# A change to a kernel

A Trainium2 kernel in Tile. Each change is traced through the code before it is run; then its result is given, and at the end why.

## The inputs

From the reference program:

~~~python
kernel_name = 'mk_recurrent_d2_jaxref_r4_4890a3'
~~~

The reference program's inputs, by name, type and shape:

~~~text
L0_attn_x: float32 [4, 1024, 512]
L0_attn_Wqkv: float32 [512, 1536]
L0_attn_bqkv: float32 [1536]
L0_attn_Wout: float32 [512, 512]
L0_attn_bout: float32 [512]
L0_attn_slopes: float32 [16]
L0_ffn_w_fc: float32 [2048, 512]
L0_ffn_w_proj: float32 [512, 2048]
L1_attn_wq: float32 [512, 512]
L1_attn_wk: float32 [512, 512]
L1_attn_wv: float32 [512, 512]
L1_attn_wo: float32 [512, 512]
L1_ffn_wq_gate: int32 [1408, 512]
L1_ffn_s_gate: float32 [1408]
L1_ffn_wq_up: int32 [1408, 512]
L1_ffn_s_up: float32 [1408]
L1_ffn_wq_down: int32 [512, 1408]
L1_ffn_s_down: float32 [512]
~~~

## The kernel

This version passes the check below. Parts that the changes do not touch are left out, as marked.

~~~python
import math
from collections import deque
from contextlib import ExitStack
import numpy as np
import concourse.bass as bass
import concourse.tile as tile
from concourse import mybir
from concourse.masks import make_identity
from concourse._compat import with_exitstack
F32 = mybir.dt.float32
F32R = mybir.dt.float32r
I32 = mybir.dt.int32
AF = mybir.ActivationFunctionType
ALU = mybir.AluOpType
AX = mybir.AxisListType
P = 128
B, N, D = 4, 1024, 512
NT = B * N
H, HD = 16, 32
KD = D // P
NTILE = NT // P
BLK = 512
TPB = BLK // P
NBLK = NT // BLK
FF0 = 2048
FF1 = 1408
NH1 = FF1 // P
QEPS = 1e-6
@with_exitstack
def kernel_body(ctx, tc, ins, out):
    nc = tc.nc
    PSUM = bass.MemoryType.PSUM
    const = ctx.enter_context(tc.tile_pool(name="const", bufs=1))
    dram = ctx.enter_context(tc.tile_pool(name="dram", bufs=1, space=bass.MemoryType.DRAM))
    x_t = ins["x"].rearrange("(t p) d -> t p d", p=P)
    out_t = out.rearrange("(t p) d -> t p d", p=P)
    psum = None
    def big(name):
        return psum.tile([P, 2, 512], F32, tag="big", name=name)
    def acc(name):
        return psum.tile([P, 512], F32, tag="acc", name=name)
    def tr(name):
        return psum.tile([P, 4, P], F32, tag="tr", name=name)
    x1 = dram.tile([NT, D], F32, tag="x1", name="x1")
    x1_t = x1.rearrange("(t p) d -> t p d", p=P)
    s0 = dram.tile([NT, D], F32, tag="s0", name="s0")
    s0_t = s0.rearrange("(t p) d -> t p d", p=P)
    ident = const.tile([P, P], F32, tag="ident", name="ident")
    make_identity(nc, ident)
    ones = const.tile([P, P], F32, tag="ones", name="ones")
    nc.vector.memset(ones, 1.0)
    eps5 = const.tile([P, 1], F32, tag="eps5", name="eps5")
    nc.vector.memset(eps5, 1e-5)
    eps6 = const.tile([P, 1], F32, tag="eps6", name="eps6")
    nc.vector.memset(eps6, 1e-6)
    onesr = const.tile([P, P], F32R, tag="onesr", name="onesr")
    nc.vector.tensor_copy(onesr, ones)
    xpool = ctx.enter_context(tc.tile_pool(name="xn", bufs=2, reuse_waits="tile"))
    def xpair(name):
        return [xpool.tile([P, KD, BLK], F32, tag=f"xp{n}", name=f"{name}_{n}") for n in range(2)]
    layer0 = ctx.enter_context(ExitStack())
    st0 = [const.tile([P, TPB, 4], F32, tag=f"st0_{i}", name=f"st0_{i}") for i in range(NBLK)]
    st1 = const.tile([P, NTILE, 2], F32, tag="st1", name="st1")
    shift = const.tile([P, NTILE], F32, tag="shift", name="shift")
    one_i = const.tile([P, TPB], I32, tag="one_i", name="one_i")
    nc.vector.memset(one_i, 1)
    xnT_d = [dram.tile([KD, P, N], F32, tag=f"xnT{b}", name=f"xnT_d{b}") for b in range(B)]
    def moments(pool, src, dst, name):
        n = src.shape[1] // 512
        bs = pool.tile([P, n, 6], F32, tag=f"bs{n}", name=f"bs_{name}")
        for c in range(n):
            nc.vector.bn_stats(bs[:, c, :], src[:, c * 512 : (c + 1) * 512])
        nc.vector.bn_aggr(dst, bs.rearrange("p c s -> p (c s)"))
    def inv_std(v, eps):
        nc.scalar.activation(v, v, AF.Sqrt, bias=eps)
        nc.vector.reciprocal(v, v)
    def root(v, eps, pool, name):
        n = v.shape[1]
        w = pool.tile([P, 3, n], F32, tag="rw", name=f"rw_{name}")
        bits = pool.tile([P, n], I32, tag="rb", name=f"rb_{name}")
# ... lines 81 to 85 left out
        for it in range(4):
# ... lines 87 to 90 left out
            y = to
    def transpose_to(dst, src, name, on_scalar):
        t = tr(f"tr_{name}")
        for k in range(4):
            nc.tensor.transpose(t[:, k, :], src[:, k * P : (k + 1) * P], ident)
        if on_scalar:
            nc.scalar.copy(dst, t)
        else:
            nc.vector.tensor_copy(dst, t)
    NH0 = FF0 // P
    f0w = layer0.enter_context(tc.tile_pool(name="f0w", bufs=1, reuse_waits="tile"))
    f0s = layer0.enter_context(tc.tile_pool(name="f0s", bufs=2, reuse_waits="tile"))
    wfc = [f0w.tile([P, FF0], F32R, tag=f"wfc{k}", name=f"wfc{k}") for k in range(KD)]
    wpj0 = 10
    wpj = [f0w.tile([P, D], F32R, tag=f"wpj{c}", name=f"wpj{c}") for c in range(wpj0)]
# ... lines 106 to 112 left out
    gam = {n: f0w.tile([P, 4], F32, tag=f"gam_{n}", name=f"gam_{n}") for n in chunks}
    part0 = {n: f0w.tile([P, NH0], F32, tag=f"part_{n}", name=f"part_{n}") for n in chunks}
    def raw0(n, c, use):
        w = f0s.tile([P, D], F32, tag="raw", name=f"raw_{n}{c}_{use}")
        nc.sync.dma_start(out=w, in_=chunks[n][c])
        return w
    def magnitude(n, c):
        nc.vector.tensor_reduce(
            part0[n][:, c : c + 1], raw0(n, c, 0), AX.X, ALU.add, apply_absolute_value=True
        )
    def thresholds(n):
        tot = tr(f"tot_{n}")[:, 0, :]
        nc.tensor.matmul(tot[:, :NH0], lhsT=ones, rhs=part0[n], start=True, stop=True)
        g = gam[n]
        nc.vector.tensor_reduce(g[:, 0:1], tot[:, :NH0], AX.X, ALU.add)
        nc.vector.tensor_scalar(g[:, 0:1], g[:, 0:1], 1.0 / (FF0 * D), None, ALU.mult)
        nc.vector.tensor_scalar(g[:, 1:2], g[:, 0:1], QEPS, 0.5, ALU.add, ALU.mult)
        nc.vector.tensor_scalar(g[:, 2:3], g[:, 1:2], -1.0, None, ALU.mult)
        nc.vector.tensor_scalar(g[:, 3:4], g[:, 0:1], 0.5, None, ALU.mult)
    def ternary(n, c, dst):
        w = raw0(n, c, 1)
        neg = f0s.tile([P, D], F32, tag="neg", name=f"neg_{n}{c}", bufs=1)
        nc.vector.tensor_scalar(neg, w, gam[n][:, 2:3], None, ALU.is_lt)
        nc.vector.scalar_tensor_tensor(dst, w, gam[n][:, 1:2], neg, ALU.is_gt, ALU.subtract)
# ... lines 137 to 151 left out
    with ExitStack() as es:
        psum = es.enter_context(
            tc.tile_pool(name="psum0", bufs=2, space=PSUM, reuse_waits="tile")
        )
        wp = es.enter_context(tc.tile_pool(name="a0w", bufs=1, reuse_waits="tile"))
        p2 = es.enter_context(tc.tile_pool(name="a0", bufs=2, reuse_waits="tile"))
        xt = {}
        def load_x(blk):
            for i in range(TPB):
                t = blk * TPB + i
                xt[t] = p2.tile([P, D], F32, tag="x", name=f"x0_{t}", bufs=4)
                nc.sync.dma_start(out=xt[t], in_=x_t[t])
        load_x(0)
        wqkv = []
        held = [w.rearrange("p k n -> p (k n)") for j in range(2) for w in xpair(f"wqkv{j}")]
# ... lines 167 to 170 left out
        bqk = wp.tile([P, 8], F32, tag="bqk", name="bqk")
# ... lines 172 to 174 left out
        slb = wp.tile([P, H], F32, tag="slb", name="slb")
        nc.sync.dma_start(out=slb, in_=ins["slopes"].partition_broadcast(P))
        slp = wp.tile([P, 4], F32, tag="slp", name="slp")
        nc.sync.dma_start(out=slp, in_=ins["slopes_p"])
        bdmask = wp.tile([P, P], F32, tag="bdmask", name="bdmask")
        nc.sync.dma_start(out=bdmask, in_=ins["c_bdmask"])
        kj = wp.tile([P, 1], F32, tag="kj", name="kj")
# ... lines 182 to 184 left out
        wout = wp.tile([P, KD, D], F32, tag="wout", name="wout")
        nc.sync.dma_start(out=wout, in_=ins["Wout"].rearrange("(k p) n -> p k n", p=P))
        dec = wp.tile([P, H, P], F32, tag="dec", name="dec")
        qdec = held[0][:, 3 * D :].rearrange("p (g i) -> p g i", i=P)
        kdec = wp.tile([P, H], F32, tag="kdec", name="kdec")
        blkdec = wp.tile([P, 4], F32, tag="blkdec", name="blkdec")
        with tc.tile_pool(name="decw", bufs=1) as dp:
            cst = dp.tile([P, 3, P], F32, tag="cst", name="cst")
# ... lines 193 to 204 left out
        state = [wp.tile([P, TPB + 1, P], F32, tag=f"st{g}", name=f"state{g}") for g in range(4)]
        xnTs, vs, oTs = {}, {}, {}
        def moments0(blk):
            st = st0[blk]
            for i in range(TPB):
                t = blk * TPB + i
                moments(p2, xt[t], st[:, i, 0:2], f"a{t}")
            nc.vector.tensor_copy(st[:, :, 2], st[:, :, 1])
            inv_std(st[:, :, 1], eps5)
            nc.vector.tensor_tensor(st[:, :, 3], st[:, :, 1], st[:, :, 1], ALU.mult)
            nc.vector.tensor_tensor(st[:, :, 3], st[:, :, 3], st[:, :, 2], ALU.mult)
            inv_std(st[:, :, 3], eps6)
            nc.vector.tensor_tensor(st[:, :, 3], st[:, :, 3], st[:, :, 1], ALU.mult)
            xnTs[blk] = p2.tile([P, KD, BLK], F32, tag="xnT", name=f"xnT0_{blk}")
        def turn0(blk, i):
            st = st0[blk]
            t = blk * TPB + i
            xn = p2.tile([P, D], F32, tag="xn", name=f"xn0_{t}")
            nc.vector.tensor_scalar(
                xn, xt.pop(t), st[:, i, 0:1], st[:, i, 1:2], ALU.subtract, ALU.mult
            )
            transpose_to(xnTs[blk][:, :, i * P : (i + 1) * P], xn, f"x0_{t}", True)
        def values(blk, i):
            if i == 0:
                vs[blk] = p2.tile([P, TPB, D], F32, tag="v", name=f"v0_{blk}")
            a = acc(f"v0ps_{blk}_{i}")
            for k in range(KD):
                nc.tensor.matmul(
                    a, lhsT=xnTs[blk][:, k, i * P : (i + 1) * P], rhs=wqkv[k][:, 2 * D : 3 * D],
                    start=(k == 0), stop=(k == KD - 1),
                )
            nc.vector.tensor_tensor(vs[blk][:, i, :], a, vb, ALU.add)
        def output(blk, i):
            a = acc(f"wo0_{blk}_{i}")
            for g in range(4):
                nc.tensor.matmul(
                    a, lhsT=oTs[blk, g][:, i * P : (i + 1) * P], rhs=wout[:, g, :],
                    start=(g == 0), stop=(g == 3),
                )
            s = p2.tile([P, D], F32, tag="s", name=f"s0_{blk}_{i}")
            nc.vector.tensor_tensor(s, a, boutb, ALU.add)
            nc.sync.dma_start(out=s0_t[blk * TPB + i], in_=s)
        def project(blk, g):
            nm = f"{blk}_{g}"
            qT = p2.tile([P, BLK], F32, tag="qT", name=f"qT0_{nm}")
            kT = p2.tile([P, BLK], F32, tag="kT", name=f"kT0_{nm}")
# ... lines 251 to 260 left out
            qd = p2.tile([P, TPB, P], F32, tag="qd", name=f"qd0_{nm}")
# ... lines 262 to 266 left out
        def turn_k(blk, g, kT):
# ... lines 268 to 271 left out
            kd = p2.tile([P, TPB, P], F32, tag="kd", name=f"kd0_{nm}", bufs=1)
# ... lines 273 to 301 left out
        def scores(blk, g, qT, kT):
# ... lines 303 to 313 left out
            for pair in range(2):
                pt = p2.tile([P, 2, TPB, P], F32, tag="pt", name=f"pt0_{nm}_{pair}", bufs=3)
# ... lines 316 to 323 left out
        def outs(blk, g, qd, pts):
# ... lines 325 to 342 left out
            oTs[blk, g] = p2.tile([P, BLK], F32, tag="oT", name=f"oT0_{nm}", bufs=6)
            nc.scalar.copy(oTs[blk, g], o)
        es.enter_context(tc.manual_schedule(engines={mybir.EngineType.PE}))
# ... lines 346 to 355 left out
        for n, (blk, g) in enumerate(steps):
# ... lines 357 to 385 left out
    with ExitStack() as es:
        pp = es.enter_context(
            tc.tile_pool(name="psumf0", bufs=1, space=PSUM, reuse_waits="tile")
        )
        p2 = es.enter_context(tc.tile_pool(name="f0", bufs=2, reuse_waits="tile"))
        def tr0(name):
            return pp.tile([P, KD, P], F32, tag="tr", name=name)
        xparts, hparts, sums, mvs, x1s, xnTp = {}, {}, {}, {}, {}, {}
        xparts[0] = xpair("xp_0")
        for c in range(wpj0, NH0):
            wpj.append(p2.tile([P, D], F32R, tag=f"wpj{c}", name=f"wpj{c}", bufs=1))
        rows = p2.tile([P, D], F32, tag="rows", name="rows", bufs=1)
        def prep_in(blk, i):
# ... lines 399 to 402 left out
            if blk:
                x = p2.tile([P, D], F32, tag="x", name=f"x0f_{t}")
            else:
                x = f0s.tile([P, D], F32, tag="raw", name=f"x0f_{t}")
            nc.sync.dma_start(out=x, in_=x_t[t])
            xq = p2.tile([P, D], F32, tag="xn" if blk == 0 and i % 2 else "xq", name=f"xq_{t}")
# ... lines 409 to 412 left out
        def turn_in(blk, i, xq):
            if blk:
                tp = tr0(f"tr_xq_{blk}_{i}")
            else:
                tp = pp.tile([P, D], F32, tag="pj", name=f"tr_xq_{blk}_{i}", bufs=5)
                tp = tp.rearrange("p (k c) -> p k c", c=P)
            for k in range(KD):
                nc.tensor.transpose(tp[:, k, :], xq[:, k * P : (k + 1) * P], ident)
            hi, lo = [a[:, :, i * P : (i + 1) * P] for a in xparts[blk]]
            nc.scalar.copy(hi.bitcast(F32R), tp)
            nc.vector.tensor_tensor(lo.bitcast(F32R), tp, hi, ALU.subtract)
        before = None
        def hidden(blk, c):
            nonlocal before
            xp = xparts[blk]
            a = pp.tile([P, BLK], F32, tag="fc", name=f"fc_{blk}_{c}", bufs=2)
# ... lines 429 to 434 left out
            h = p2.tile([P, BLK], F32, tag="h", name=f"h_{blk}_{c}", bufs=3)
            nc.scalar.activation(h, a, AF.Gelu, scale=gam["fc"][:, 0:1])
            hp = [
                p2.tile([P, BLK], F32R, tag=f"hp{n}", name=f"hp{n}_{blk}_{c}", bufs=10)
# ... lines 439 to 441 left out
            sq = p2.tile([P, BLK], F32, tag="sq", name=f"sq_{blk}_{c}")
            nc.scalar.activation(sq, h, AF.Square)
            nc.vector.tensor_tensor(hp[1], h, hp[0].bitcast(F32), ALU.subtract)
            if c == 0:
                sums[blk] = p2.tile([P, 2, BLK], F32, tag="sums", name=f"sums_{blk}")
# ... lines 447 to 455 left out
        def stats(blk):
# ... lines 457 to 464 left out
            mv = mvs[blk] = p2.tile([P, 4, TPB], F32, tag="mv", name=f"mv_{blk}")
# ... lines 466 to 473 left out
        ds = {}
        def proj(blk, i, c):
            t = blk * TPB + i
            if c == 0:
                ds[i] = pp.tile([P, D], F32, tag="pj", name=f"pj_{t}", bufs=5)
            for n in range(2):
                nc.tensor.matmul(
                    ds[i], lhsT=hparts[blk, c][n][:, i * P : (i + 1) * P], rhs=wpj[c],
                    start=(c == 0 and n == 0), stop=(c == NH0 - 1 and n == 1),
                )
        def gate(blk, i):
            t = blk * TPB + i
            mv = mvs[blk]
            last = blk == NBLK - 1 and i >= 2
            x = p2.tile([P, D], F32, tag="x" if last else "xr", name=f"x0r_{t}")
            nc.sync.dma_start(out=x, in_=x_t[t])
            s = p2.tile([P, D], F32, tag="xq" if last else "s", name=f"s0_{t}")
            nc.sync.dma_start(out=s, in_=s0_t[t])
            sc = mv[:, 3, i : i + 1]
            y = p2.tile([P, D], F32, tag="y", name=f"y0_{t}")
            nc.vector.scalar_tensor_tensor(y, rows, mv[:, 0, i : i + 1], ds.pop(i), ALU.mult, ALU.add)
            th = x1s[t] = p2.tile([P, D], F32, tag="th", name=f"th0_{t}", bufs=5)
            nc.scalar.activation(th, y, AF.Tanh, scale=sc)
            nc.vector.scalar_tensor_tensor(th, th, 1.0, y, ALU.add, ALU.mult)
            nc.vector.scalar_tensor_tensor(th, th, sc, s, ALU.mult, ALU.mult)
            nc.gpsimd.tensor_tensor(th, th, x, ALU.add)
            nc.sync.dma_start(out=x1_t[t], in_=th)
            moments(p2, th, st1[:, t, :], f"c{t}")
        def norm1(blk):
            ts = slice(blk * TPB, (blk + 1) * TPB)
            root(st1[:, ts, 1], 1e-5, p2, f"n{blk}")
            nc.vector.scalar_tensor_tensor(
                shift[:, ts], st1[:, ts, 0], -1.0, st1[:, ts, 1], ALU.mult, ALU.mult
            )
        def turn_out(blk, i):
            t = blk * TPB + i
            if i == 0:
                xnTp[blk] = p2.tile([P, KD, BLK], F32, tag="xnTp", name=f"xnTp_{blk}", bufs=1)
            xn = p2.tile([P, D], F32, tag="xn", name=f"xn1_{t}")
# ... lines 513 to 525 left out
        es.enter_context(tc.manual_schedule(engines={mybir.EngineType.PE}))
# ... lines 527 to 529 left out
        for g in range(NH0 * NBLK + 2 + 2 * TPB):
# ... lines 531 to 550 left out
            if blk and c % 2 and c < 2 * TPB:
                gate(blk - 1, c // 2)
            if blk and (c == 12 or (blk == NBLK and c == 9)):
                norm1(blk - 1)
            if pending and c % 3 == 0:
                pending()
                pending = None
            if 0 < blk < NBLK and c >= 14:
                turn_out(blk - 1, c - 14)
            if blk >= 2 and c in (0, 2):
                turn_out(blk - 2, 2 + c // 2)
    layer0.close()
    s1 = dram.tile([NT, D], F32, tag="s1", name="s1")
    s1_t = s1.rearrange("(t p) d -> t p d", p=P)
    with ExitStack() as es:
        pp = es.enter_context(
            tc.tile_pool(name="psuma", bufs=1, space=PSUM, reuse_waits="tile")
        )
        w0 = es.enter_context(tc.tile_pool(name="a1w", bufs=1, reuse_waits="tile"))
        wp = es.enter_context(tc.tile_pool(name="a1c", bufs=1, reuse_waits="tile"))
        p2 = es.enter_context(tc.tile_pool(name="a1", bufs=2, reuse_waits="tile"))
        def ring(name):
            return pp.tile([P, 2, 512], F32, tag="ring", name=name, bufs=3)
        def acc1(name):
            return pp.tile([P, 512], F32, tag="acc1", name=name)
        TB = N // P
        QKS = 1.0 / math.sqrt(HD)
        W, xnTs, heads = {}, {}, {}
        def load1(b):
            xnTs[b] = xpair(f"xnT1_{b}")
            for h in range(2):
                load = nc.sync.dma_start(
                    out=xnTs[b][h],
                    in_=xnT_d[b].rearrange("k p n -> p k n")[:, :, h * BLK : (h + 1) * BLK],
                )
                if b:
                    tc.keep_in_program_order(load)
        for n in ("wk", "wq", "wv", "wo"):
            W[n] = w0.tile([P, KD, D], F32, tag=n, name=n)
# ... lines 590 to 594 left out
        cs = w0.tile([P, 2, N], F32, tag="cs", name="cs")
# ... lines 596 to 598 left out
        second = wp.tile([P, 1], F32, tag="second", name="second")
        nc.sync.dma_start(out=second, in_=ins["c_second"])
        partner = []
        for i in range(2):
            m2 = wp.tile([P, TPB, P], F32, tag=f"m2_{i}", name=f"m2_{i}")
            nc.vector.memset(m2, 0.0)
            twice.append(m2)
            rr = wp.tile([P, 512], F32, tag=f"rr_{i}", name=f"rr_{i}")
            nc.vector.memset(rr, 0.0)
            partner.append(rr)
        def cols4(out, lhsT, rhs, start, stop):
            for r0 in range(0, P, HD):
                nc.tensor.matmul(
                    out[r0 : r0 + HD, :], lhsT=lhsT[:, r0 : r0 + HD], rhs=rhs,
                    start=start, stop=stop,
                )
        def late(i):
            t = NTILE - TPB + i
            x = p2.tile([P, D], F32, tag="x", name=f"x1_{t}", bufs=1)
            nc.sync.dma_start(out=x, in_=x1_t[t])
            xn = p2.tile([P, D], F32, tag="xn", name=f"xn1_{t}", bufs=1)
            nc.scalar.activation(
                xn, x, AF.Identity, bias=shift[:, t : t + 1], scale=st1[:, t, 1:2]
            )
            return xn
        def late_turn(i, xn):
            cols = slice((TB - TPB + i) * P, (TB - TPB + i + 1) * P)
            tp = acc1(f"tr_x1_l{i}").rearrange("p (k c) -> p k c", c=P)
            for k in range(KD):
                nc.tensor.transpose(tp[:, k, :], xn[:, k * P : (k + 1) * P], ident)
            xt = p2.tile([P, KD, P], F32, tag="xt", name=f"xt_l{i}", bufs=1)
            nc.scalar.copy(xt, tp)
            nc.sync.dma_start(out=xnT_d[B - 1].rearrange("k p n -> p k n")[:, :, cols], in_=xt)
        def heads_in(b, g, bank):
            nm = f"{b}_{g}"
            v = p2.tile([P, TB, P], F32, tag="v", name=f"v1_{nm}", bufs=3)
            kT = p2.tile([P, N], F32, tag="wkT", name=f"wkT1_{nm}", bufs=3)
            qT = p2.tile([P, N], F32, tag="wqT", name=f"wqT1_{nm}", bufs=3)
            heads[b, g] = v, kT, qT
            def turned(n, dst, half):
# ... lines 639 to 649 left out
                raw = p2.tile([P, 512], F32, tag="raw", name=f"raw_{n}_{nm}_{half}")
# ... lines 651 to 678 left out
            ]
        def total(z, part, kb, n):
            for h in range(4):
                nc.tensor.matmul(
                    z[h * HD : (h + 1) * HD, :], lhsT=ones[:, :HD], rhs=part[:, h, :],
                    start=(kb == 0), stop=(kb == n - 1),
                )
        def divide(u, yr, z):
            b, g, qh = u
            zs = p2.tile([P, 512], F32, tag="zs", name=f"zs_{b}_{g}_{qh}", bufs=1)
            nc.scalar.copy(zs, z)
            yT = p2.tile([P, 512], F32, tag=f"yT{qh}", name=f"yT_{b}_{g}_{qh}", bufs=5 + qh)
            for c in range(TPB):
                cols = slice(c * P, (c + 1) * P)
                nc.vector.reciprocal(zs[:, cols], zs[:, cols])
            nc.gpsimd.tensor_tensor(yT, yr, zs, ALU.mult)
            yTs[b][g, qh] = yT
        def wo_out(b, qh, yT, bank):
            def chain(i):
                a = bank(f"wo1_{b}_{i}")
                c0 = (i % TPB) * P
                for g in range(4):
                    for j in range(2):
                        cols = slice(j * 256, (j + 1) * 256)
                        cols4(
                            a[:, cols], yT[g, qh][:, c0 : c0 + P], W["wo"][:, g, cols],
                            g == 0 and j == 0, g == 3 and j == 1,
                        )
                        if g < 3 or j == 0:
                            yield
                so = p2.tile([P, D], F32, tag="so", name=f"so_{b}_{i}")
                nc.scalar.copy(so, a)
                nc.sync.dma_start(out=s1_t[b * TB + i], in_=so)
                yield
            return [chain(i) for i in range(qh * TPB, (qh + 1) * TPB)]
        spots = 0
        def spread(name):
            nonlocal spots
            spots += 1
            return ring(name)[:, 0, :] if spots % 2 else acc1(name)
        def advance(parts):
            nonlocal chain
            for _ in range(parts):
                if chain is not None:
                    next(chain)
# ... lines 724 to 736 left out
        def turn_max(u):
            tp = acc1(f"tr_m_{u}")
            for i in range(TPB):
                nc.tensor.transpose(tp[:, i * P : (i + 1) * P], twice[u % 2][:, i, :], ident)
            mf = p2.tile([P, 512], F32, tag="mf", name=f"mf_{u}", bufs=1)
            nc.scalar.copy(mf, tp)
            mh = p2.tile([P, 512], F32R, tag="mh", name=f"mh_{u}", bufs=1)
            nc.scalar.copy(mh, mf)
            mTs[u] = p2.tile([P, 512], F32R, tag="mT", name=f"mT_{u}")
            nc.vector.scalar_tensor_tensor(
                mTs[u], mh.bitcast(F32), second, mf, ALU.mult, ALU.add
            )
        def expo(u, kb, pT):
            b, g, qh = units[u]
            _, kT, qT = heads[b, g]
            sks = [ring(f"sk_{u}_{kb}_{pair}") for pair in range(2)]
            for h in range(4):
                r = slice(h * HD, (h + 1) * HD)
                nc.tensor.matmul(
                    sks[h // 2][:, h % 2, :], lhsT=kT[r, kb * P : (kb + 1) * P],
                    rhs=qT[r, qh * 512 : (qh + 1) * 512], start=True, stop=False,
                )
            for h in range(4):
                r = slice(h * HD, h * HD + 2)
                nc.tensor.matmul(
                    sks[h // 2][:, h % 2, :], lhsT=onesr[r, :], rhs=mTs[u][r, :],
                    start=False, stop=True,
                )
            for pair in range(2):
                nc.scalar.activation(
                    pT[:, 2 * pair : 2 * pair + 2, :], sks[pair], AF.Exp, scale=QKS
                )
        def weigh(u, kb, pT, y):
            v = heads[units[u][0], units[u][1]][0]
            for h in range(4):
                r = slice(h * HD, (h + 1) * HD)
                nc.tensor.matmul(
                    y[r, :], lhsT=v[:, kb, r], rhs=pT[:, h, :],
                    start=(kb == 0), stop=(kb == TB - 1),
                )
        es.enter_context(tc.manual_schedule(engines={mybir.EngineType.PE}))
        units = [(b, g, qh) for b in range(B) for g in range(4) for qh in range(2)]
        nu, LAG = len(units), TB + 2
        yTs = {b: {} for b in range(B)}
        chain = None
        for c in heads_in(0, 0, spread):
            chain = c
            advance(8)
        must, spare = deque(), deque()
        mx, mTs, pTs, ys, parts, lates, soon = {}, {}, {}, {}, {}, {}, {}
        for s in range(TB * nu + LAG + 1):
            e = s - LAG
            if s % (2 * TB) == 0 and s < TB * nu:
                assert not must
                n = s // (2 * TB) + 1
# ... lines 792 to 808 left out
            if s < TB * nu:
                u, j = divmod(s, TB)
                if j == 0:
                    mx[u] = p2.tile([P, TPB, 4, 2], F32, tag="mx", name=f"mx_{u}")
                for pair in range(2):
                    top(u, j, pair, mx[u])
                if j == TB - 1:
                    m2 = twice[u % 2].rearrange("p q (h c) -> p q h c", c=HD)
                    for c in range(2):
                        nc.vector.tensor_reduce(m2[:, :, :, c], mx[u], AX.X, ALU.max, negate=True)
                    del mx[u]
            if 1 <= e <= TB * nu:
                u, kb = divmod(e - 1, TB)
                if kb == 0:
                    ys[u] = pp.tile([P, 512], F32, tag="y", name=f"y_{u}")
                weigh(u, kb, pTs[e - 1], ys[u])
                if u == nu - 1:
                    if kb == 0:
                        z_last = acc1("z_last")
                    total(z_last, pTs[e - 1], kb, TB)
                pTs.pop(e - 2, None)
                if kb == TB - 1:
                    yr = p2.tile([P, 512], F32, tag="yr", name=f"yr_{u}", bufs=1)
                    nc.scalar.copy(yr, ys[u])
                    ys[u] = yr
                    if u == nu - 1:
                        divide(units[u], yr, z_last)
            held = 0
            if s % TB == 0 and 0 < s <= TB * nu:
                turn_max(s // TB - 1)
            elif s % TB == 4 and 0 <= s // TB - 2 < nu - 1:
                u = s // TB - 2
                z = ring(f"z_{u}")[:, 0, :] if s >= TB * nu else acc1(f"z_{u}")
                total(z, parts.pop(u), 0, 1)
                divide(units[u], ys.pop(u), z)
                b, g, qh = units[u]
                if g == 3:
                    soon[s + 4] = b, qh, yTs[b]
            elif s in lates:
                late_turn(*lates.pop(s))
            else:
                held = 1
                advance(1)
            if 0 <= e < TB * nu:
                u, kb = divmod(e, TB)
                pT = pTs[e] = p2.tile([P, 4, 512], F32, tag="pT", name=f"pT_{e}", bufs=3)
                expo(u, kb, pT)
                if u == nu - 1:
                    pass
                elif kb == 1:
                    parts[u] = p2.tile([P, 4, 512], F32, tag="part", name=f"part_{u}")
                    nc.gpsimd.tensor_tensor(parts[u], pTs[e - 1], pT, ALU.add)
                elif kb:
                    nc.gpsimd.tensor_tensor(parts[u], parts[u], pT, ALU.add)
            advance(4 - held)
        for new in [*soon.values(), (*units[-1][::2], yTs[B - 1])]:
            spare.extend(wo_out(*new, spread))
        for chain in spare:
            advance(8)
    def ffn1_slots():
        pp = es1.enter_context(
            tc.tile_pool(name="psumf1", bufs=1, space=PSUM, reuse_waits="tile")
        )
        wp = es1.enter_context(tc.tile_pool(name="f1w", bufs=1, reuse_waits="tile"))
        p2 = es1.enter_context(tc.tile_pool(name="f1", bufs=2, reuse_waits="tile"))
        es1.enter_context(tc.manual_schedule(engines={mybir.EngineType.PE}))
        def prep2(blk):
            b, h = divmod(blk, 2)
            xs = p2.tile([P, KD, BLK], F32, tag="xs", name=f"xs_{blk}", bufs=1)
            xp = [a.bitcast(F32R) for a in xpair(f"xp1_{blk}")]
            for k in range(KD):
                nc.sync.dma_start(out=xs[:, k, :], in_=xnT_d[b][k, :, h * BLK : (h + 1) * BLK])
                nc.scalar.copy(xp[0][:, k, :], xs[:, k, :])
                nc.vector.tensor_tensor(
                    xp[1][:, k, :], xs[:, k, :], xp[0][:, k, :].bitcast(F32), ALU.subtract
                )
            return xp
        ws = {}
        def weight(n, c):
            q = p2.tile([P, KD, P], I32, tag="wint", name=f"{n}_int{c}", bufs=4)
            if n == "down":
                src = ins["wq_downT"][c * P : (c + 1) * P, :].rearrange("p (k n) -> p k n", n=P)
            else:
                src = ins[f"wq_{n}T"][:, c * P : (c + 1) * P].rearrange("(k p) n -> p k n", p=P)
            nc.sync.dma_start(out=q, in_=src)
            w = ws[n, c] = wp.tile([P, KD, P], F32R, tag=f"{n}{c}", name=f"w{n}{c}")
            nc.vector.tensor_scalar(w, q, -128.0, None, ALU.add)
        xp = prep2(0)
        sg = wp.tile([P, NH1], F32, tag="sg", name="sg")
        nc.sync.dma_start(out=sg, in_=ins["s_gate"])
        su = wp.tile([P, NH1], F32, tag="su", name="su")
        nc.sync.dma_start(out=su, in_=ins["s_up"])
        for c in range(NH1 + 2):
            for n, d in (("gate", c), ("up", c), ("down", c - 2)):
                if 0 <= d < NH1:
                    weight(n, d)
        sdb = wp.tile([P, D], F32, tag="sdb", name="sdb")
        nc.sync.dma_start(out=sdb, in_=ins["s_down"].partition_broadcast(P))
        sg2 = wp.tile([P, NH1], F32, tag="sg2", name="sg2")
        nc.vector.tensor_scalar(sg2, sg, 0.5, None, ALU.mult)
        sgu = wp.tile([P, NH1], F32, tag="sgu", name="sgu")
        nc.vector.tensor_tensor(sgu, sg2, su, ALU.mult)
        hparts, ds = {}, {}
        def gated(blk, c, xp):
            gu = []
            for n in ("gate", "up"):
                a = pp.tile([P, BLK], F32, tag="gu", name=f"{n}_{blk}_{c}", bufs=3)
                for k in range(KD):
                    for m in range(2):
                        nc.tensor.matmul(
                            a, lhsT=ws[n, c][:, k, :], rhs=xp[m][:, k, :],
                            start=(k == 0 and m == 0), stop=(k == KD - 1 and m == 1),
                        )
                gu.append(a)
            h = p2.tile([P, BLK], F32, tag="h", name=f"h1_{blk}_{c}", bufs=3)
            nc.scalar.activation(h, gu[0], AF.Tanh, scale=sg2[:, c : c + 1])
            nc.vector.scalar_tensor_tensor(h, h, 1.0, gu[0], ALU.add, ALU.mult)
            nc.vector.scalar_tensor_tensor(h, h, sgu[:, c : c + 1], gu[1], ALU.mult, ALU.mult)
            hp = [
                p2.tile([P, BLK], F32R, tag=f"hp{n}", name=f"hp1{n}_{blk}_{c}", bufs=10)
                for n in range(2)
            ]
            nc.scalar.copy(hp[0], h)
            nc.vector.tensor_tensor(hp[1], h, hp[0].bitcast(F32), ALU.subtract)
            hparts[blk, c] = hp
        def down(blk, i, c):
            if c == 0:
                ds[i] = pp.tile([P, D], F32, tag="dn", name=f"dn_{blk}_{i}", bufs=5)
            w = ws["down", c].rearrange("p k n -> p (k n)")
            for n in range(2):
                nc.tensor.matmul(
                    ds[i], lhsT=hparts[blk, c][n][:, i * P : (i + 1) * P], rhs=w,
                    start=(c == 0 and n == 0), stop=(c == NH1 - 1 and n == 1),
                )
        def gate(blk, i):
            t = blk * TPB + i
            s = p2.tile([P, D], F32, tag="s", name=f"s1_{t}")
            nc.sync.dma_start(out=s, in_=s1_t[t])
            x = p2.tile([P, D], F32, tag="x", name=f"x2_{t}")
            nc.sync.dma_start(out=x, in_=x1_t[t])
            z = p2.tile([P, D], F32, tag="z", name=f"z1_{t}")
            nc.vector.tensor_tensor(z, ds.pop(i), sdb, ALU.mult)
            th = p2.tile([P, D], F32, tag="th", name=f"th1_{t}")
            nc.scalar.activation(th, z, AF.Tanh, scale=0.5)
            nc.vector.scalar_tensor_tensor(th, th, 1.0, z, ALU.add, ALU.mult)
            nc.vector.scalar_tensor_tensor(th, th, 0.5, s, ALU.mult, ALU.mult)
            nc.gpsimd.tensor_tensor(th, th, x, ALU.add)
            nc.sync.dma_start(out=out_t[t], in_=th)
        order = [(n, c) for n in ("gate", "up", "down") for c in range(NH1)]
        most = const.tile([P, len(order)], F32, tag="most", name="most")
        for g in range(NH1 * NBLK + 2 + 2 * TPB):
            blk, c = divmod(g, NH1)
            if blk < NBLK:
                gated(blk, c, xp)
                if c == 5 and blk + 1 < NBLK:
                    nxt = prep2(blk + 1)
                if c == NH1 - 1:
                    xp = nxt
            for i in range(TPB):
                q = g - 2 - 2 * i
                if 0 <= q < NH1 * NBLK:
                    down(q // NH1, i, q % NH1)
                    if q % NH1 == NH1 - 1:
                        gate(q // NH1, i)
            m = g - 2 * NH1
            if 0 <= m < len(order):
                nc.vector.tensor_reduce(
                    most[:, m : m + 1], ws[order[m]].bitcast(F32), AX.XY, ALU.max,
                    apply_absolute_value=True,
                )
            if m == len(order):
                over = const.tile([P, 1], F32, tag="over", name="over")
                nc.vector.tensor_reduce(over, most, AX.X, ALU.max)
            if m == len(order) + 2:
                tot = pp.tile([P, BLK], F32, tag="gu", name="tr_over", bufs=3)[0:1, :P]
                nc.tensor.transpose(tot, over, ident)
                top = const.tile([1, 1], F32, tag="top", name="top")
                nc.vector.tensor_reduce(top, tot, AX.X, ALU.max)
                nc.vector.tensor_scalar(top, top, 4095.5, None, ALU.is_gt)
                again = const.tile([1, 1], I32, tag="again", name="again")
                nc.vector.tensor_copy(again, top)
        return again
    def ffn1_whole():
        nonlocal psum
        psum = es1.enter_context(
            tc.tile_pool(name="psum1w", bufs=2, space=PSUM, reuse_waits="tile")
        )
        wp = es1.enter_context(tc.tile_pool(name="f1ww", bufs=1, reuse_waits="tile"))
        p2 = es1.enter_context(tc.tile_pool(name="f1wp", bufs=2, reuse_waits="tile"))
        sg = wp.tile([P, NH1], F32, tag="sg", name="sgw")
        nc.sync.dma_start(out=sg, in_=ins["s_gate"])
        su = wp.tile([P, NH1], F32, tag="su", name="suw")
        nc.sync.dma_start(out=su, in_=ins["s_up"])
        sdb = wp.tile([P, D], F32, tag="sdb", name="sdbw")
        nc.sync.dma_start(out=sdb, in_=ins["s_down"].partition_broadcast(P))
        sg2 = wp.tile([P, NH1], F32, tag="sg2", name="sg2w")
        nc.vector.tensor_scalar(sg2, sg, 0.5, None, ALU.mult)
        sgu = wp.tile([P, NH1], F32, tag="sgu", name="sguw")
        nc.vector.tensor_tensor(sgu, sg2, su, ALU.mult)
        wg, wu, wd = [], [], []
        def weight(n, c, src, lst):
            q = p2.tile([P, KD, P], I32, tag="wint", name=f"{n}_int{c}w", bufs=4)
            nc.sync.dma_start(out=q, in_=src)
            w = wp.tile([P, KD, P], F32, tag=f"w{n}{c}", name=f"w{n}{c}w")
            nc.vector.tensor_scalar(w, q, -128.0, None, ALU.add)
            lst.append(w)
# ... lines 1015 to 1023 left out
        def prep2(blk):
            for i in range(TPB):
                t = blk * TPB + i
                x2[t] = p2.tile([P, D], F32, tag="x", name=f"x2_{t}w", bufs=8)
                nc.sync.dma_start(out=x2[t], in_=x1_t[t])
            xnT = p2.tile([P, KD, BLK], F32, tag="xnT", name=f"xnT2_{blk}w")
            for i in range(TPB):
                t = blk * TPB + i
                xn = p2.tile([P, D], F32, tag="xn", name=f"xn2_{t}w")
                nc.gpsimd.tensor_scalar(
                    xn, x2[t], st1[:, t, 0:1], st1[:, t, 1:2], ALU.subtract, ALU.mult
                )
                tp = tr(f"tr_x2_{t}w")
                for k in range(KD):
                    nc.tensor.transpose(tp[:, k, :], xn[:, k * P : (k + 1) * P], ident)
                nc.scalar.copy(xnT[:, :, i * P : (i + 1) * P], tp)
            return xnT
        def gated(blk, xnT):
            hs = []
            for c in range(NH1):
                gu = big(f"gu_{blk}_{c}w")
                for n, w in enumerate((wg, wu)):
                    for k in range(KD):
                        nc.tensor.matmul(
                            gu[:, n, :], lhsT=w[c][:, k, :], rhs=xnT[:, k, :],
                            start=(k == 0), stop=(k == KD - 1),
                        )
                h = p2.tile([P, BLK], F32, tag="h", name=f"h1_{blk}_{c}w", bufs=13)
                nc.scalar.activation(h, gu[:, 0, :], AF.Tanh, scale=sg2[:, c : c + 1])
                nc.vector.scalar_tensor_tensor(h, h, 1.0, gu[:, 0, :], ALU.add, ALU.mult)
                nc.vector.scalar_tensor_tensor(
                    h, h, sgu[:, c : c + 1], gu[:, 1, :], ALU.mult, ALU.mult
                )
                hs.append(h)
            return hs
        def down(blk, hs):
            for i in range(TPB):
                t = blk * TPB + i
                s = p2.tile([P, D], F32, tag="s", name=f"s1_{t}w")
                nc.sync.dma_start(out=s, in_=s1_t[t])
                d = acc(f"dn_{t}w")
                for c in range(NH1):
                    nc.tensor.matmul(
                        d, lhsT=hs[c][:, i * P : (i + 1) * P], rhs=wd[c],
                        start=(c == 0), stop=(c == NH1 - 1),
                    )
                z = p2.tile([P, D], F32, tag="z", name=f"z1_{t}w")
                nc.vector.tensor_tensor(z, d, sdb, ALU.mult)
                th = p2.tile([P, D], F32, tag="th", name=f"th1_{t}w")
                nc.scalar.activation(th, z, AF.Tanh, scale=0.5)
                nc.vector.scalar_tensor_tensor(th, th, 1.0, z, ALU.add, ALU.mult)
                nc.vector.scalar_tensor_tensor(th, th, 0.5, s, ALU.mult, ALU.mult)
                nc.gpsimd.tensor_tensor(th, th, x2.pop(t), ALU.add)
                nc.sync.dma_start(out=out_t[t], in_=th)
        xnT = prep2(0)
        for blk in range(NBLK):
            hs = gated(blk, xnT)
            if blk + 1 < NBLK:
                xnT = prep2(blk + 1)
            down(blk, hs)
    with ExitStack() as es1:
        again = ffn1_slots()
    again = nc.values_load(again[0:1, 0:1], min_val=0, max_val=1)
    with tc.If(again > 0):
        with ExitStack() as es1:
            ffn1_whole()
def _constants():
# ... lines 1091 to 1114 left out
):
# ... lines 1116 to 1143 left out
    arrays, ins = {}, {}
    for name, v in given.items():
        v = np.ascontiguousarray(v)
        arrays[f"in_{name}"] = v
        ins[name] = nc.dram_tensor(
            f"in_{name}", v.shape, mybir.dt.from_np(v.dtype), kind="ExternalInput"
        ).ap()
    out = nc.dram_tensor("out", (NT, D), F32, kind="ExternalOutput").ap()
# ... lines 1152 to 1156 left out
~~~

## The check

Each version is built for the chip and then run in the instruction-level simulator with its race detector on. The run must end, and the outputs must be finite and agree with the reference within bounds. A version can fail by a data race, a semaphore race, a deadlock, NaN or inf, wrong values, a read of memory that it has not written, or a refusal by the build. The simulator fills memory that was never written with NaN and refuses most reads of bytes that still belong to an earlier tile. Tile gives a tile its slot at its first write; tiles of one tag take their slots in the order in which the code first writes them, while other ready work may be reordered; a deadlock over slots is found when the kernel is built. The race detector takes semaphore waits and drains, with what follows from them, as order. Queue order serves between TensorE's matmuls and transposes, except in the row-tile case below; on another engine it does not order a compute instruction's write after an earlier compute instruction's read, whatever the distance. It also counts as data races, when nothing orders them, two engines on one PSUM bank and 32-partition quadrant, reads included; two matmuls from different row tiles of one tiling mode into one bank and quadrant; and two Pool instructions in which different Q7 cores both read or both write the same 16 partitions, the cores being counted from each operand's start partition. A wait on an engine's compute instruction covers its earlier compute instructions. Most reads of SBUF or PSUM bytes last written under another tensor's name are refused, padding included.

## Change 1, to the kernel above

~~~diff
--- before.py
+++ after.py
@@ -562,11 +562,46 @@
     layer0.close()
     s1 = dram.tile([NT, D], F32, tag="s1", name="s1")
     s1_t = s1.rearrange("(t p) d -> t p d", p=P)
+    es1 = ExitStack()
+    w0 = es1.enter_context(tc.tile_pool(name="a1w", bufs=1, reuse_waits="tile"))
+    needed = []
+    for c in range(NH1 + 2):
+        needed += [
+            (n, d) for n, d in (("gate", c), ("up", c), ("down", c - 2)) if 0 <= d < NH1
+        ]
+    quads = ["wk", "wq", "wv", "cs", "wo"]
+    fours, ws = {}, {}
+    def weight(stage, pool):
+        m = len(ws)
+        n, c = needed[m]
+        q = stage(f"{n}_int{c}").bitcast(I32).rearrange("p (k n) -> p k n", n=P)
+        if n == "down":
+            src = ins["wq_downT"][c * P : (c + 1) * P, :].rearrange("p (k n) -> p k n", n=P)
+        else:
+            src = ins[f"wq_{n}T"][:, c * P : (c + 1) * P].rearrange("(k p) n -> p k n", p=P)
+        load = nc.sync.dma_start(out=q, in_=src)
+        j = m // 4
+        if j not in fours:
+            tag = quads[j] if j < len(quads) else f"wf{j}"
+            fours[j] = pool.tile([P, KD, D], F32, tag=tag, name=f"wf{j}")
+        w = ws[n, c] = fours[j][:, m % 4, :].bitcast(F32R).rearrange("p (k n) -> p k n", n=P)
+        nc.vector.tensor_scalar(w, q, -128.0, None, ALU.add)
+        return load
+    def parts1(blk, stage):
+        b, h = divmod(blk, 2)
+        xp = [a.bitcast(F32R) for a in xpair(f"xp1_{blk}")]
+        for k in range(KD):
+            xs = stage(f"xs_{blk}_{k}")
+            nc.sync.dma_start(out=xs, in_=xnT_d[b][k, :, h * BLK : (h + 1) * BLK])
+            nc.scalar.copy(xp[0][:, k, :], xs)
+            nc.vector.tensor_tensor(
+                xp[1][:, k, :], xs, xp[0][:, k, :].bitcast(F32), ALU.subtract
+            )
+        return xp
     with ExitStack() as es:
         pp = es.enter_context(
             tc.tile_pool(name="psuma", bufs=1, space=PSUM, reuse_waits="tile")
         )
-        w0 = es.enter_context(tc.tile_pool(name="a1w", bufs=1, reuse_waits="tile"))
         wp = es.enter_context(tc.tile_pool(name="a1c", bufs=1, reuse_waits="tile"))
         p2 = es.enter_context(tc.tile_pool(name="a1", bufs=2, reuse_waits="tile"))
         def ring(name):
@@ -774,6 +809,20 @@
                     y[r, :], lhsT=v[:, kb, r], rhs=pT[:, h, :],
                     start=(kb == 0), stop=(kb == TB - 1),
                 )
+        def exps(e):
+            if not 0 <= e < TB * nu:
+                return
+            u, kb = divmod(e, TB)
+            pT = pTs[e] = p2.tile([P, 4, 512], F32, tag="pT", name=f"pT_{e}", bufs=3)
+            expo(u, kb, pT)
+            k0, add = (TB // 2, nc.vector) if u == nu - 1 else (0, nc.gpsimd)
+            if kb == k0 + 1:
+                parts[u] = p2.tile([P, 4, 512], F32, tag="part", name=f"part_{u}")
+                add.tensor_tensor(parts[u], pTs[e - 1], pT, ALU.add)
+            elif kb > k0:
+                add.tensor_tensor(parts[u], parts[u], pT, ALU.add)
+        def raw1(name):
+            return p2.tile([P, 512], F32, tag="raw", name=name)
         es.enter_context(tc.manual_schedule(engines={mybir.EngineType.PE}))
         units = [(b, g, qh) for b in range(B) for g in range(4) for qh in range(2)]
         nu, LAG = len(units), TB + 2
@@ -817,6 +866,9 @@
                     for c in range(2):
                         nc.vector.tensor_reduce(m2[:, :, :, c], mx[u], AX.X, ALU.max, negate=True)
                     del mx[u]
+            late_exp = s >= TB * nu
+            if late_exp:
+                exps(e)
             if 1 <= e <= TB * nu:
                 u, kb = divmod(e - 1, TB)
                 if kb == 0:
@@ -825,23 +877,22 @@
                 if u == nu - 1:
                     if kb == 0:
                         z_last = acc1("z_last")
-                    total(z_last, pTs[e - 1], kb, TB)
+                    if kb < TB // 2:
+                        total(z_last, pTs[e - 1], kb, TB)
                 pTs.pop(e - 2, None)
                 if kb == TB - 1:
                     yr = p2.tile([P, 512], F32, tag="yr", name=f"yr_{u}", bufs=1)
                     nc.scalar.copy(yr, ys[u])
                     ys[u] = yr
-                    if u == nu - 1:
-                        divide(units[u], yr, z_last)
             held = 0
+            zu = (s - (6 if s >= TB * nu else 4)) // TB - 2
             if s % TB == 0 and 0 < s <= TB * nu:
                 turn_max(s // TB - 1)
-            elif s % TB == 4 and 0 <= s // TB - 2 < nu - 1:
-                u = s // TB - 2
-                z = ring(f"z_{u}")[:, 0, :] if s >= TB * nu else acc1(f"z_{u}")
-                total(z, parts.pop(u), 0, 1)
-                divide(units[u], ys.pop(u), z)
-                b, g, qh = units[u]
+            elif s % TB == (6 if s >= TB * nu else 4) and 0 <= zu < nu - 1:
+                z = ring(f"z_{zu}")[:, 0, :] if s >= TB * nu else acc1(f"z_{zu}")
+                total(z, parts.pop(zu), 0, 1)
+                divide(units[zu], ys.pop(zu), z)
+                b, g, qh = units[zu]
                 if g == 3:
                     soon[s + 4] = b, qh, yTs[b]
             elif s in lates:
@@ -849,21 +900,20 @@
             else:
                 held = 1
                 advance(1)
-            if 0 <= e < TB * nu:
-                u, kb = divmod(e, TB)
-                pT = pTs[e] = p2.tile([P, 4, 512], F32, tag="pT", name=f"pT_{e}", bufs=3)
-                expo(u, kb, pT)
-                if u == nu - 1:
-                    pass
-                elif kb == 1:
-                    parts[u] = p2.tile([P, 4, 512], F32, tag="part", name=f"part_{u}")
-                    nc.gpsimd.tensor_tensor(parts[u], pTs[e - 1], pT, ALU.add)
-                elif kb:
-                    nc.gpsimd.tensor_tensor(parts[u], parts[u], pT, ALU.add)
+            if not late_exp:
+                exps(e)
             advance(4 - held)
-        for new in [*soon.values(), (*units[-1][::2], yTs[B - 1])]:
-            spare.extend(wo_out(*new, spread))
+            if s >= TB * (nu - 2) and s < TB * nu:
+                tc.keep_in_program_order(weight(raw1, w0))
+        soon = [*soon.values()]
+        for new in soon:
+            spare.extend(wo_out(*new, lambda name: ring(name)[:, 0, :]))
         for chain in spare:
+            advance(8)
+        total(z_last, parts.pop(nu - 1), TB - 1, TB)
+        divide(units[-1], ys.pop(nu - 1), z_last)
+        xp1 = parts1(0, raw1)
+        for chain in wo_out(*units[-1][::2], yTs[B - 1], spread):
             advance(8)
     def ffn1_slots():
         pp = es1.enter_context(
@@ -872,36 +922,15 @@
         wp = es1.enter_context(tc.tile_pool(name="f1w", bufs=1, reuse_waits="tile"))
         p2 = es1.enter_context(tc.tile_pool(name="f1", bufs=2, reuse_waits="tile"))
         es1.enter_context(tc.manual_schedule(engines={mybir.EngineType.PE}))
-        def prep2(blk):
-            b, h = divmod(blk, 2)
-            xs = p2.tile([P, KD, BLK], F32, tag="xs", name=f"xs_{blk}", bufs=1)
-            xp = [a.bitcast(F32R) for a in xpair(f"xp1_{blk}")]
-            for k in range(KD):
-                nc.sync.dma_start(out=xs[:, k, :], in_=xnT_d[b][k, :, h * BLK : (h + 1) * BLK])
-                nc.scalar.copy(xp[0][:, k, :], xs[:, k, :])
-                nc.vector.tensor_tensor(
-                    xp[1][:, k, :], xs[:, k, :], xp[0][:, k, :].bitcast(F32), ALU.subtract
-                )
-            return xp
-        ws = {}
-        def weight(n, c):
-            q = p2.tile([P, KD, P], I32, tag="wint", name=f"{n}_int{c}", bufs=4)
-            if n == "down":
-                src = ins["wq_downT"][c * P : (c + 1) * P, :].rearrange("p (k n) -> p k n", n=P)
-            else:
-                src = ins[f"wq_{n}T"][:, c * P : (c + 1) * P].rearrange("(k p) n -> p k n", p=P)
-            nc.sync.dma_start(out=q, in_=src)
-            w = ws[n, c] = wp.tile([P, KD, P], F32R, tag=f"{n}{c}", name=f"w{n}{c}")
-            nc.vector.tensor_scalar(w, q, -128.0, None, ALU.add)
-        xp = prep2(0)
+        def stage(name):
+            return p2.tile([P, 512], F32, tag="stage", name=name, bufs=6)
+        xp = xp1
         sg = wp.tile([P, NH1], F32, tag="sg", name="sg")
         nc.sync.dma_start(out=sg, in_=ins["s_gate"])
         su = wp.tile([P, NH1], F32, tag="su", name="su")
         nc.sync.dma_start(out=su, in_=ins["s_up"])
-        for c in range(NH1 + 2):
-            for n, d in (("gate", c), ("up", c), ("down", c - 2)):
-                if 0 <= d < NH1:
-                    weight(n, d)
+        while len(ws) < len(needed):
+            weight(stage, w0 if len(ws) < 4 * len(quads) else wp)
         sdb = wp.tile([P, D], F32, tag="sdb", name="sdb")
         nc.sync.dma_start(out=sdb, in_=ins["s_down"].partition_broadcast(P))
         sg2 = wp.tile([P, NH1], F32, tag="sg2", name="sg2")
@@ -942,18 +971,22 @@
                 )
         def gate(blk, i):
             t = blk * TPB + i
-            s = p2.tile([P, D], F32, tag="s", name=f"s1_{t}")
+            s = p2.tile([P, D], F32, tag="s", name=f"s1_{t}", bufs=4)
             nc.sync.dma_start(out=s, in_=s1_t[t])
-            x = p2.tile([P, D], F32, tag="x", name=f"x2_{t}")
+            x = p2.tile([P, D], F32, tag="x", name=f"x2_{t}", bufs=4)
             nc.sync.dma_start(out=x, in_=x1_t[t])
-            z = p2.tile([P, D], F32, tag="z", name=f"z1_{t}")
-            nc.vector.tensor_tensor(z, ds.pop(i), sdb, ALU.mult)
-            th = p2.tile([P, D], F32, tag="th", name=f"th1_{t}")
-            nc.scalar.activation(th, z, AF.Tanh, scale=0.5)
-            nc.vector.scalar_tensor_tensor(th, th, 1.0, z, ALU.add, ALU.mult)
-            nc.vector.scalar_tensor_tensor(th, th, 0.5, s, ALU.mult, ALU.mult)
-            nc.gpsimd.tensor_tensor(th, th, x, ALU.add)
-            nc.sync.dma_start(out=out_t[t], in_=th)
+            z = p2.tile([P, D], F32, tag="z", name=f"z1_{t}", bufs=4)
+            th = p2.tile([P, D], F32, tag="th", name=f"th1_{t}", bufs=4)
+            d = ds.pop(i)
+            last = t == NTILE - 1
+            for h in range(2 if last else 1):
+                c = slice(h * D // 2, (h + 1) * D // 2) if last else slice(0, D)
+                nc.vector.tensor_tensor(z[:, c], d[:, c], sdb[:, c], ALU.mult)
+                nc.scalar.activation(th[:, c], z[:, c], AF.Tanh, scale=0.5)
+                nc.vector.scalar_tensor_tensor(th[:, c], th[:, c], 1.0, z[:, c], ALU.add, ALU.mult)
+                nc.vector.scalar_tensor_tensor(th[:, c], th[:, c], 0.5, s[:, c], ALU.mult, ALU.mult)
+                (nc.vector if last else nc.gpsimd).tensor_tensor(th[:, c], th[:, c], x[:, c], ALU.add)
+                nc.sync.dma_start(out=out_t[t][:, c], in_=th[:, c])
         order = [(n, c) for n in ("gate", "up", "down") for c in range(NH1)]
         most = const.tile([P, len(order)], F32, tag="most", name="most")
         for g in range(NH1 * NBLK + 2 + 2 * TPB):
@@ -961,7 +994,7 @@
             if blk < NBLK:
                 gated(blk, c, xp)
                 if c == 5 and blk + 1 < NBLK:
-                    nxt = prep2(blk + 1)
+                    nxt = parts1(blk + 1, stage)
                 if c == NH1 - 1:
                     xp = nxt
             for i in range(TPB):
@@ -1081,7 +1114,7 @@
             if blk + 1 < NBLK:
                 xnT = prep2(blk + 1)
             down(blk, hs)
-    with ExitStack() as es1:
+    with es1:
         again = ffn1_slots()
     again = nc.values_load(again[0:1, 0:1], min_val=0, max_val=1)
     with tc.If(again > 0):
~~~

### Trace

1. Hunks in order.
 - (a) `es1 = ExitStack()`; pool `a1w` moves from `es` to `es1`. New `weight` (staged int32, four weights per 8 KiB tile, tags wk, wq, wv, cs, wo, then wf5 onward) and `parts1` (xpair tags xp0/xp1).
 - (b) `exps` takes over the exp step. The last unit sums chunks 4..7 on VectorE in a `part` tile. `raw1` reuses tag `raw`.
 - (c) For s >= 256 `exps` runs before `weigh`, and `total` on z_last runs for kb < 4 only. The u=30 divide moves from s=260 to 262.
 - (d) Weights are loaded at s=240..255. The tail has ring-bank chains, then the final total, divide, `parts1(0)`, and last chains.
 - (e) `ffn1_slots`: `stage` with bufs=6, leftover weights, s/x/z/th with bufs=4, and the last tile in halves. The outer block becomes `with es1`.

2. Pool nesting. `a1w` opens before psuma, a1c and a1, which close with `es`; then psumf1, f1w and f1 open above it. The order is last-in, first-out. `with es1:` closes everything before `ffn1_whole` runs under a fresh `es1`, so the fallback gains no space use.

3. The weight tiles. `needed` has 33 entries.
 - m=0 is (gate,0) into fours[0], tag wk; m=15 is fours[3], tag cs; m=16..19 is tag wo; m=20..32 is wf5..wf8 in `wp`.
 - s=240..255 makes 16 calls, so `ffn1_slots` starts at m=16, and `len(ws) < 20` chooses w0 for exactly fours[4].
 - cs is [P,2,1024] and the quad [P,4,512]: both 8192 B.
 - Each 2 KiB quarter is written by its own `tensor_scalar` under the new tile's name before any matmul. wf8 has only quarter 0 written, and only that is read.
 - The output is F32R through a bitcast, so the matmul operands keep their dtype. Views [P,4,128] and `p (k n)` are contiguous.

4. Can the new wk tile replace W["wk"] too early? Heads for n=15 are queued at s=224, `assert not must` is skipped at s=256 but holds at s=240, and `top` for u=30 reads heads(3,3) from s=240. Apart from a chain possibly still in hand, the readers of wk, wq, wv and cs are traced by then. Parts of heads_in are left out. Tile makes the first write of fours[j] wait for the old tile's release, so early overwriting is excluded; W["wo"] is reused only after the final chains.

5. Tag `raw`, two slots: load m waits for the conversion of m-2, which needs only the quad slot. The heads that also used `raw` are traced earlier. Loads in program order therefore have no later dependency to wait on. The operands are legal: DMA int32 to int32 on SP, VectorE int32 to F32R in SBUF.

6. `exps`, ordinary unit: kb=1 creates part from `pTs[e-1]` and pT; kb=2..7 accumulate, as before. Unit 31 has k0=4: kb=4 does nothing, kb=5 makes chunks 4+5, then 6 and 7 are added. z_last gets kb 0..3 with start at kb=0; the final call `total(z_last, parts.pop(nu - 1), TB - 1, TB)` has start false and stop true. All eight chunks are counted once.

7. pT slots and the reordered tail. At s=256, e=246: pT_246 takes pT_243's slot, whose `weigh` was issued at e=244. `pTs[e-1]` is not popped until the following step's `e - 2`, so kb=5 and `weigh` both find it. At s=266, e=256: `exps` returns and weigh(31,7) reads pTs[255]. mTs[31] is made at s=256, and expo for unit 31 starts at s=258. The order closes.

8. u=30 divide: at s=262, `zu` = 256//8 - 2 = 30. part_30 ends with e=247 at s=257, and yr_30 is copied at s=258; yr_31 comes only at s=266. For s=252, zu=29, identical to the old formula. yr with one slot is free in time. part_31 (s=263) takes part_29's slot, read at s=252.

9. acc1 has one slot. z_last takes it at s=259 and now keeps it until the divide after the loop. Does anything ask for acc1 between? turn_max stops at 256; the z at 262 uses ring; the soon chains use the explicit ring lambda. The remaining question is soon[266] in the loop, whose pop lies in left-out lines. The old key 264 lay in the loop too: twelve advances at four a step would have left a chain unfinished, and `for chain in spare` would have dropped it. So the passing code evidently does not start it there, though whether 266 is treated the same rests on an unseen line. Spare work for b=2 was queued by s=208 and has the free steps from 240 on.

10. PSUM banks: ring 3x2, acc1 1, y 1 make eight. The open z_last group lives alone in its bank while chains use ring banks, so no foreign `first_mm` clears its bits; the Trainium skill's PSUM page gives a zero region as one bank by written quadrants. `total` keeps K=128, thus one row tile.

11. `parts1(0, raw1)`: xpair slots follow load1's tiles, released after heads. xs is written by DMA first. xnT_d[0] was completed in the earlier layer. `xp1` is handed to `ffn1_slots`, and xpool outlives `es`. Closing.

12. Space in the f1 phase, bytes per partition: w0 40960; wp 32768+2048+256 = 35072; p2 stage 12288, h 6144, hp 40960, s/x/z/th 32768 = 92160; xpool 32768; const tiles printed near 2900. Total about 203860, 199 KiB. The Trainium skill's SBUF page leaves about 208 KiB, so roughly 9 KiB remain. The attention phase adds no slots.

13. `gate`, tile 31: halves 0:256 and 256:512. Each half's z, th, s and x are written before being read, the PSUM read is VectorE's, and the GpSimd path sees SBUF only. The DMA stores both halves. Other tiles use slice(0, 512), the old arithmetic.

14. Names: `chain` stays the outer variable that `advance` takes as nonlocal; each wo_out chain yields 7+1 = 8 times, matching `advance(8)`. `soon` becomes a list only after the loop.

15. Weighing: no certain fault was found. The riskiest access is the long hold of acc1 by z_last, closed in the printed code by the ring lambda and by `total`/`divide` preceding the `spread` chains. The residual doubt is the unseen handling of soon[266]. The forecast is a pass.

Verdict before the run: it passes the check (chance of passing: 81 in 100).

### Result

The version passed the check.

## Why change 1 passed

A near version deadlocked:

~~~text
DeadlockException: Deadlock detected!
Tile wo1_3_1_22742 (needed by I-22743, InstMatmult from kernel.py::646) is waiting for a slot of tag 'acc1' of pool 'psuma' (bufs=1); all of that tag's slots are held by z_last_22564.
If the tiles on a line above must be live at the same time, raise bufs= for their tag or give some of them another tag.
  line 1185, in kernel: with tile.TileContext(nc) as tc:
~~~

From that version to this one:

~~~diff
--- before.py
+++ after.py
@@ -908,5 +908,5 @@
         soon = [*soon.values()]
         for new in soon:
-            spare.extend(wo_out(*new, spread))
+            spare.extend(wo_out(*new, lambda name: ring(name)[:, 0, :]))
         for chain in spare:
             advance(8)
~~~

The weakest place is the long life of `z_last` in the only slot of tag `acc1`. Previously the last unit's `total` finished and `divide` ran inside the loop, so `acc1` was free before the tail. Now the loop adds only kb 0..3. The closing `total(z_last, parts.pop(nu - 1), TB - 1, TB)` and `divide(units[-1], ys.pop(nu - 1), z_last)` stand after the `for chain in spare` chains, so those chains run while `z_last` is live.

In the near version they allocate through `spread`, which alternates between `ring(name)[:, 0, :]` and `acc1(name)`. The message shows `wo1_3_1_22742` waiting for a slot of `acc1`, held by `z_last_22564`. The slot is freed only after `divide` copies the sum. The final matmul of `total` comes later in the code than the blocked matmul, and `tc.manual_schedule` covers TensorE, so neither can proceed.

This version passes `lambda name: ring(name)[:, 0, :]`, so these tail chains take only `ring` slots. `spread` returns only for the chains written after `divide`. The deciding rule comes from the message: a tile waits while all of its tag's slots are held.

On a chip. No chip run of this version is shown, and a pass in the simulator leaves that open.

The trace in hindsight. Step 9 decided it: it recounted when `z_last` takes `acc1` (s=259), saw that it stays until the divide after the loop, and named the ring lambda as what keeps the chains off that slot. Step 15 ranked this as the riskiest access. Step 9's guess about `soon` rested on left-out lines. The near message, with a tile `wo1_3_1` and a difference only in the tail lambda, shows that the b=3, qh=0 work was still in `soon` at the tail. That fits key 266, set at s=262. Whether older spare chains could reach `acc1` between s=259 and 266 was also unseen; the pass leaves no deadlock there. Steps 4, 5 and 11 lean partly on left-out lines in heads_in and turn_out.

To carry over. When a change keeps a tile of a one-slot tag alive past a loop, check every later allocation of that tag that precedes its last read in code order, including allocations made by a helper that alternates between tags.
